# A change to a kernel

A Trainium2 kernel in Tile for eight cores. Each change is traced through the code before it is run; then its result is given, and at the end why.

## The inputs

From the reference program:

~~~python
kernel_name = 'mk_seq_postln_d1_jaxref_r4_01a5a1'
~~~

The reference program's inputs, by name, type and shape, before any split over the cores:

~~~text
L0_attn_x: bfloat16 [8, 512, 256]
L0_attn_Wkqv: bfloat16 [4, 256, 768]
L0_attn_Wm1: bfloat16 [4, 256, 512]
L0_attn_bm1: bfloat16 [4, 512]
L0_attn_Wm2: bfloat16 [4, 256, 256]
L0_attn_bm2: bfloat16 [4, 256]
L0_attn_gn_g: bfloat16 [4, 256]
L0_attn_gn_b: bfloat16 [4, 256]
L0_attn_Wf1: bfloat16 [4, 256, 512]
L0_attn_bf1: bfloat16 [4, 512]
L0_attn_Wf2: bfloat16 [4, 512, 256]
L0_attn_bf2: bfloat16 [4, 256]
L0_attn_ln_g: bfloat16 [4, 256]
L0_attn_ln_b: bfloat16 [4, 256]
L0_ffn_Wr: bfloat16 [256, 8]
L0_ffn_br: bfloat16 [8]
L0_ffn_W1: bfloat16 [8, 256, 1024]
L0_ffn_b1: bfloat16 [8, 1024]
L0_ffn_W2: bfloat16 [8, 1024, 256]
L0_ffn_b2: bfloat16 [8, 256]
~~~

## The kernel

This version passes the check below. Parts that the changes do not touch are left out, as marked.

~~~python
import numpy as np
import concourse.bass as bass
from concourse import mybir
BF = mybir.dt.bfloat16
F32 = mybir.dt.float32
HF = mybir.dt.float16
I32 = mybir.dt.int32
ALU = mybir.AluOpType
ACTF = mybir.ActivationFunctionType
AX = mybir.AxisListType
L, T, D = 4, 512, 256
E, F = 8, 1024
H = 256
QM, QA, QB, QK = 1597263007.0, -3.2380736180447443, 4.713306446460327, 6.127038652446029
QC = QK ** -0.5
def input_shard_spec():
    return {"L0_attn_x": (("core_a", "core_b", "hbm"), None, None)}
def kernel(tc, ins, outs):
    nc = tc.nc
    out = outs[0]
    PE, ACT, DVE, POOL, SP = nc.tensor, nc.scalar, nc.vector, nc.gpsimd, nc.sync
    x_in = ins["L0_attn_x"]
# ... lines 23 to 37 left out
    ):
        def psA(shape, dtype=F32):
            return psp.tile(shape, dtype, tag="pa", name="pa", bufs=4)
        def psB(shape, dtype=F32):
            return psp.tile(shape, dtype, tag="pb", name="pb", bufs=4)
        def rsqrt(vk, n):
            z, w, t, r = (small.tile([128, n], F32, name=f"rq{i}_{n}") for i in range(4))
            DVE.tensor_scalar(z[:].bitcast(I32), vk.bitcast(I32), -0.5, QM, op0=ALU.mult, op1=ALU.add)
            if n == 1:
                DVE.scalar_tensor_tensor(w[:], in0=z[:], scalar=z[:, 0:1], in1=vk, op0=ALU.mult, op1=ALU.mult)
            else:
                DVE.tensor_mul(w[:], z[:], z[:])
                DVE.tensor_mul(w[:], w[:], vk)
            DVE.scalar_tensor_tensor(t[:], in0=w[:], scalar=QA, in1=w[:], op0=ALU.add, op1=ALU.mult)
            i = DVE.scalar_tensor_tensor(r[:], in0=t[:], scalar=QB, in1=z[:], op0=ALU.add, op1=ALU.mult)
            return r, i
        def order(later, earlier):
            tc.add_manual_dep(later.ins, earlier.ins.name, mybir.DependencyInfo(mybir.DependencyClass.NoSync, mybir.DependencyReason.DATA), reason="order")
        pe_order = tc.manual_schedule(engines={mybir.EngineType.PE})
        identf = const.tile([128, 128], F32, name="identf")
        POOL.memset(identf[:], 1.0)
        POOL.affine_select(out=identf[:], in_=identf[:], compare_op=ALU.is_equal, fill=0.0, base=0, pattern=[[-1, 128]], channel_multiplier=1)
        ident = const.tile([128, 128], BF, name="ident")
        DVE.tensor_copy(ident[:], identf[:])
        identh = const.tile([128, 128], HF, name="identh")
        DVE.tensor_copy(identh[:], identf[:])
        mask2 = const.tile([128, H], F32, name="mask2")
# ... lines 65 to 67 left out
        epsc = const.tile([128, 2], F32, name="epsc")
        DVE.memset(epsc[:, 0:1], 0.0)
        DVE.memset(epsc[:, 1:2], 1e-5)
        ones = const.tile([128, 1], HF, name="ones")
        DVE.memset(ones[:], 1.0)
        onesp = const.tile([128, 128], F32, name="onesp")
        DVE.memset(onesp[:], 1.0 / 128.0)
        junk = const.tile([128, 512], BF, name="junk")
        DVE.memset(junk[:], 0.0)
        def warm(n, behind=None, pool=psA):
            p = pool([128, 512])
            for _ in range(n):
                i = PE.matmul(p[:], lhsT=junk[:, 0:128], rhs=junk[:], start=True, stop=True, skip_group_check=True)
                if behind is not None:
                    order(i, behind)
        x0N = const.tile([128, 4, D], BF, name="x0N")
        wsb = {}
        def loadw(name, key, l, cols, kc, eng=SP):
            t = wts.tile([128, kc, cols], BF, name=f"{key}_{l}")
            eng.dma_start(out=t[:], in_=ins["L0_attn_" + name][l].rearrange("(c p) n -> p c n", p=128))
            wsb[key, l] = t
# ... lines 89 to 93 left out
        rowsA = const.tile([80, 128], BF, name="rowsA")
# ... lines 95 to 107 left out
        rn = const.tile([128, 4], F32, name="rn")
        POOL.dma_start(out=rn[:], in_=rn_dram[:])
        lgr = const.tile([128, L, D], BF, name="lgr")
        lbr = const.tile([128, L, D], BF, name="lbr")
# ... lines 112 to 114 left out
        rowsB = const.tile([64, 128], BF, name="rowsB")
# ... lines 116 to 121 left out
        ktab = const.tile([128, 3, 2, 8], F32, name="ktab")
        br_bc = const.tile([128, E], BF, name="br_bc")
        wr_sb = const.tile([128, 2, E], BF, name="wr_sb")
        b2_sb = const.tile([E, D], BF, name="b2_sb")
# ... lines 126 to 131 left out
        for e in range(E):
            t = wts.tile([128, 2, F], BF, name=f"w1_{e}")
            SP.dma_start(out=t[:], in_=W1[e].rearrange("(c p) n -> p c n", p=128))
            w1_sb.append(t)
            t = wts.tile([128, F // 128, D], BF, name=f"w2_{e}")
# ... lines 137 to 141 left out
        x0T = [const.tile([128, 2, H], HF, name=f"x0T{h}") for h in range(2)]
# ... lines 143 to 148 left out
        cols = const.tile([128, 80], F32, name="cols")
        gbf = const.tile([128, 8], F32, name="gbf")
        bf2b = const.tile([128, 8], BF, name="bf2b")
        bm2b = const.tile([128, 8], BF, name="bm2b")
        gnc = const.tile([128, 8], F32, name="gnc")
        def columns():
            pb = psA([128, 128], BF)
            PE.transpose(pb[:, 0:80], rowsA[:], ident[0:80, 0:80])
            DVE.tensor_copy(cols[:], pb[:, 0:80])
            DVE.tensor_add(gbf[:], grp("L0_attn_gn_b"), grp("L0_attn_bf2"))
            DVE.tensor_copy(bf2b[:], grp("L0_attn_bf2"))
            DVE.tensor_copy(bm2b[:], grp("L0_attn_bm2"))
            DVE.tensor_scalar_mul(gnc[:], grp("L0_attn_gn_g"), QC)
        def col(n, l, c, per=2):
            i = off[n] + l * per + c
            return cols[:, i:i + 1]
        def grp(n, cnt=8):
            return cols[:, off[n]:off[n] + cnt]
        x0lb = [const.tile([128, 2, D], HF, name=f"x0lb{h}") for h in range(2)]
# ... lines 168 to 170 left out
        x1N = [const.tile([128, 2, D], HF, name=f"x1N{h}") for h in range(2)]
        def norm_stats(ps, behind=(None, None)):
            s6 = small.tile([128, 2, 6], F32, name="s6")
            m2 = small.tile([128, 2, 2], F32, name="m2")
            for t in range(2):
                i = DVE.bn_stats(s6[:, t, :], ps[t])
                if behind[t] is not None:
                    order(i, behind[t])
                DVE.bn_aggr(m2[:, t, :], s6[:, t, :])
            vk = small.tile([128, 2], F32, name="vk")
            DVE.tensor_scalar(vk[:], m2[:, :, 1], 1e-5, QK, op0=ALU.add, op1=ALU.mult)
            r, i = rsqrt(vk[:], 2)
            return m2, r, i
        x1T = [const.tile([128, 2, H], HF, name=f"x1T{h}") for h in range(2)]
        class Layer:
            def __init__(self, l, xT):
                self.l, self.xT = l, xT
                self.W, self.m1, self.m2, self.f1, self.f2 = (wsb[k, l] for k in ("kqv", "m1", "m2", "f1", "f2"))
                self.kT, self.qT, self.v, self.sd, self.rd, self.rvN, self.rvT, self.u, self.hgb, self.y, self.g, self.nat, self.x = ({} for _ in range(13))
                self.ft, self.ps, self.pm = {}, {}, {}
            def fold_turn(self, parts, pool):
                for i, key in parts:
                    p = pool([128, 2, D], BF)
                    for o in range(2):
                        for c in range(2):
                            PE.transpose(p[:, o, c * 128:(c + 1) * 128], self.W[:, c, i * D + o * 128:i * D + (o + 1) * 128], ident[:])
                    t = act.tile([128, 2, D], BF, name=f"fold{key}", bufs=1)
                    ACT.copy(t[:], p[:])
                    self.ft[key] = t
            def fold_qk(self):
                p = psB([128, 2, D])
                for d in range(2):
                    for o in range(2):
                        PE.matmul(p[:, d, :], lhsT=self.ft["q"][:, o, d * 128:(d + 1) * 128], rhs=self.ft["k"][:, o, :],
                                  start=(o == 0), stop=(o == 1), skip_group_check=True)
                self.A = act.tile([128, 2, D], HF, name="foldA", bufs=2)
                ACT.mul(self.A[:], p[:], 1.0 / 16.0)
            def fold_vm(self):
                ps = []
                for d in range(2):
                    p = psB([128, 2 * D])
                    for o in range(2):
                        PE.matmul(p[:], lhsT=self.ft["v"][:, o, d * 128:(d + 1) * 128], rhs=self.m1[:, o, :], start=(o == 0), stop=(o == 1))
                    ps.append(p)
                self.vm_psum = ps
            def fold_vm_copy(self, after):
                m1 = act.tile([128, 2, 2 * D], HF, name="foldM", bufs=1)
                for d in range(2):
                    order(DVE.tensor_copy(m1[:, d, :], self.vm_psum[d][:]), after)
                self.m1 = m1
            def query(self, h):
                p = psA([128, 2, H])
                for c in range(2):
                    for m in range(2):
                        PE.matmul(p[:, m, :], lhsT=self.A[:, c, m * 128:(m + 1) * 128], rhs=self.xT[h][:, c, :],
                                  start=(c == 0 and m == 0), stop=(c == 1), skip_group_check=True)
                self.qT[h] = act.tile([128, 2, H], HF, name=f"qT{h}", bufs=1)
                (ACT.copy if h else DVE.tensor_copy)(self.qT[h][:], p[:])
            def values(self, h):
                n = act.tile([128, 2, D], HF, name=f"v{h}", bufs=1)
                if h == 0:
                    for t in range(2):
                        POOL.tensor_mul(n[:, t, :], self.nat_in[h][:, t, :], lgr[:, self.l - 1, :])
                        self.v_done = POOL.tensor_add(n[:, t, :], n[:, t, :], lbr[:, self.l - 1, :])
                else:
                    DVE.tensor_mul(n[:], self.nat_in[h][:], lgr[:, self.l - 1:self.l, :].to_broadcast([128, 2, D]))
                    DVE.tensor_add(n[:], n[:], lbr[:, self.l - 1:self.l, :].to_broadcast([128, 2, D]))
                self.v[h] = n
            def kq(self, h):
                for dst, base, nm in ((self.kT, 0, "kT"), (self.qT, 256, "qT")):
                    p = psA([128, 2, H])
                    for m in range(2):
                        for c in range(2):
                            PE.matmul(p[:, m, :], lhsT=self.W[:, c, base + m * 128:base + (m + 1) * 128], rhs=self.xT[h][:, c, :],
                                      start=(c == 0), stop=(c == 1), skip_group_check=True)
                    dst[h] = act.tile([128, 2, H], HF, name=nm + str(h), bufs=1)
                    if base == 0:
                        ACT.copy(dst[h][:], p[:])
                    else:
                        DVE.tensor_scalar_mul(dst[h][:], p[:], 1.0 / 16.0)
            def residual(self, h):
                hg = act.tile([128, 2, H], HF, name=f"hgb{h}", bufs=1)
                for c in range(2):
                    i = POOL.tensor_scalar_add(hg[:, c, :], self.xT[h][:, c, :], gbf[:, self.l * 2 + c:self.l * 2 + c + 1])
                    if self.l:
                        order(i, self.v_done)
                self.hgb[h] = hg
            def diag(self, h):
                p = psA([128, 3, 128])
                for j in range(2):
                    for c in range(2):
                        PE.matmul(p[:, 0:3:2, :] if j == 0 else p[:, 1, :], lhsT=self.kT[h][:, c, j * 128:(j + 1) * 128], rhs=self.qT[h][:, c, j * 128:H],
                                  start=(c == 0), stop=(c == 1), skip_group_check=True)
                s = act.tile([128, 384], HF, name=f"sd{h}", bufs=1)
                DVE.tensor_mul(s[:, 0:H], p[:, 0:2, :].rearrange("p b i -> p (b i)"), mask2[:])
                ACT.copy(s[:, H:384], p[:, 2, :])
                self.sd[h] = s
            def cross(self):
                p = psA([128, 2, H])
                for j in range(2):
                    for c in range(2):
                        PE.matmul(p[:, j, :], lhsT=self.kT[0][:, c, j * 128:(j + 1) * 128], rhs=self.qT[1][:, c, :],
                                  start=(c == 0), stop=(c == 1), skip_group_check=True)
                self.so = act.tile([128, 2, H], HF, name="so", bufs=1)
                ACT.copy(self.so[:, 0, :], p[:, 0, :])
                DVE.tensor_copy(self.so[:, 1, :], p[:, 1, :])
            def vproj(self, h):
                p = psA([128, 2, D])
                for t in range(2):
                    for c in range(2):
                        PE.matmul(p[:, t, :], lhsT=self.xT[h][:, c, t * 128:(t + 1) * 128], rhs=self.W[:, c, 512:768],
                                  start=(c == 0), stop=(c == 1), skip_group_check=True)
                self.v[h] = act.tile([128, 2, D], HF, name=f"v{h}", bufs=1)
                ACT.copy(self.v[h][:], p[:])
            def blocks(self, h, i):
                own = [(self.v[h][:, 0, :], self.sd[h][:, i * H:i * H + 128])]
                if i == 1:
                    own.append((self.v[h][:, 1, :], self.sd[h][:, 128:H]))
                if h == 1:
                    own = [(self.v[0][:, j, :], self.so[:, j, i * 128:i * 128 + 128]) for j in range(2)] + own
                return own
            def denom(self, h):
                p = psB([128, 2])
                for i in range(2):
                    bl = self.blocks(h, i)
                    for k, (_, s) in enumerate(bl):
                        PE.matmul(p[:, i:i + 1], lhsT=s, rhs=ones[:], start=(k == 0), stop=(k == len(bl) - 1), skip_group_check=True)
                r = small.tile([128, 2], F32, name=f"rd{h}")
                DVE.tensor_reduce(out=r[:], in_=p[:].unsqueeze(2), axis=AX.X, op=ALU.add, apply_absolute_value=True)
                DVE.tensor_max(r[:], r[:], rn[:, 2 * h:2 * h + 2])
                DVE.reciprocal(r[:], r[:])
                self.rd[h] = r
            def mix(self, h):
                ps = [psA([128, D])[:] for _ in range(2)]
                n = act.tile([128, 2, D], HF, name=f"rvN{h}", bufs=1)
                for i in range(2):
                    bl = self.blocks(h, i)
                    for k, (v, s) in enumerate(bl):
                        PE.matmul(ps[i], lhsT=s, rhs=v, start=(k == 0), stop=(k == len(bl) - 1), skip_group_check=True)
                for i in range(2):
                    if i == 1:
                        ACT.mul(n[:, i, :], ps[i], self.rd[h][:, i:i + 1])
                    else:
                        DVE.tensor_scalar_mul(n[:, i, :], ps[i], self.rd[h][:, i:i + 1])
                self.rvN[h] = n
            def turn(self, h):
                p = psA([128, 2, H], HF)
                for c in range(2):
                    for t in range(2):
                        PE.transpose(p[:, c, t * 128:(t + 1) * 128], self.rvN[h][:, t, c * 128:(c + 1) * 128], identh[:])
                t = act.tile([128, 2, H], HF, name=f"rvT{h}", bufs=1)
                self.turned = DVE.tensor_copy(t[:], p[:])
                self.rvT[h] = t
            def gated(self, h):
                sg = act.tile([128, 2, H], HF, name=f"sg{h}", bufs=1)
                u = act.tile([128, 2, H], HF, name=f"uT{h}", bufs=1)
                for gate in (1, 0):
                    if gate and h == 0:
                        p = [psB([128, H])[:] for _ in range(2)]
                    else:
                        bank = psB([128, 2, H])
                        p = [bank[:, f, :] for f in range(2)]
                    for f in range(2):
# ... lines 334 to 342 left out
            def gate_mul(self, h):
                p, sg, u = self.gated_in
                for f in range(2):
                    i = DVE.scalar_tensor_tensor(u[:, f, :], in0=p[f], scalar=col("L0_attn_bm1", self.l, f, 4), in1=sg[:, f, :], op0=ALU.add, op1=ALU.mult)
                self.u[h] = u
            def pre_norm(self):
                self.pst = psA([128, 2])
                PE.matmul(self.pst[:], lhsT=onesp[:], rhs=epsc[:], start=True, stop=False)
                self.gall = small.tile([128, 4], F32, name="gall")
                POOL.tensor_copy(self.gall[:, 0:2], gnc[:, self.l * 2:self.l * 2 + 2])
            def proj_bias(self, h):
                if h == 1:
                    bank = psA([128, 2, H])
                    pm = [bank[:, m, :] for m in range(2)]
                else:
                    pm = [psA([128, H])[:] for m in range(2)]
                for m in range(2):
                    b = self.l * 2 + m
                    PE.matmul(pm[m], lhsT=ident[:], rhs=bm2b[:, b:b + 1].to_broadcast([128, H]), start=(m == 0 or h == 0), stop=False, skip_group_check=True)
                self.pm[h] = pm
                if h == 1:
                    self.bank = bank
            def proj(self, h):
                pm = self.pm[h]
                if h == 1:
                    self.st = small.tile([128, 3, 6], F32, name="st")
                for c in range(2):
                    for m in range(2):
                        PE.matmul(pm[m], lhsT=self.m2[:, c, m * 128:(m + 1) * 128], rhs=self.u[h][:, c, :],
                                  start=False, stop=(c == 1), skip_group_check=True)
                if h == 1:
                    DVE.bn_stats(self.st[:, 0, :], self.bank[:].rearrange("p m t -> p (m t)"))
                else:
                    for m in range(2):
                        DVE.bn_stats(self.st[:, 1 + m, :], pm[m])
                self.pm[h] = pm
            def ffn_bias(self):
                self.bfc = const.tile([128, 4], F32, name=f"bfc{self.l}")
                pb = psA([128, 4])
                for f in range(4):
                    for c in range(2):
                        PE.matmul(pb[:, f:f + 1], lhsT=self.f1[:, c, f * 128:(f + 1) * 128], rhs=bf2b[:, self.l * 2 + c:self.l * 2 + c + 1], start=(c == 0), stop=(c == 1), skip_group_check=True)
                o0 = off["L0_attn_bf1"] + self.l * 4
                DVE.tensor_sub(self.bfc[:], cols[:, o0:o0 + 4], pb[:])
            def ffn_pre(self):
                self.pre = [psB([128, 2, H]) for _ in range(2)]
                for c in range(2):
                    for f in range(4):
                        PE.matmul(self.pre[f // 2][:, f % 2, :], lhsT=self.f1[:, c, f * 128:(f + 1) * 128], rhs=self.hgb[0][:, c, :],
                                  start=(c == 0 and f % 2 == 0), stop=False, skip_group_check=True)
            def stats(self):
                mv = small.tile([128, 2], F32, name="mv")
                DVE.bn_aggr(mv[:], self.st[:].rearrange("p a b -> p (a b)"))
                DVE.scalar_tensor_tensor(mv[:, 1:2], in0=mv[:, 0:1], scalar=mv[:, 0:1], in1=mv[:, 1:2], op0=ALU.mult, op1=ALU.add)
                PE.matmul(self.pst[:], lhsT=onesp[:], rhs=mv[:], start=False, stop=True)
            def norm(self):
                mu, ex = self.pst[:, 0:1], self.pst[:, 1:2]
                nv, z, w, t = (small.tile([128, 1], F32, name=f"gn{i}") for i in range(4))
                zz, gr = (small.tile([128, 4], F32, name=f"gz{i}") for i in range(2))
                ga = self.gall
                DVE.tensor_scalar(nv[:], mu, mu, ex, op0=ALU.mult, op1=ALU.subtract)
                DVE.tensor_scalar(ga[:, 2:4], ga[:, 0:2], mu, -1.0, op0=ALU.mult, op1=ALU.mult)
                DVE.tensor_scalar(z[:].bitcast(I32), nv[:].bitcast(I32), -0.5, QM - 2.0 ** 30, op0=ALU.mult, op1=ALU.add)
                DVE.scalar_tensor_tensor(w[:], in0=z[:], scalar=z[:, 0:1], in1=nv[:], op0=ALU.mult, op1=ALU.mult)
                DVE.tensor_scalar_mul(zz[:], ga[:], z[:, 0:1])
                DVE.scalar_tensor_tensor(t[:], in0=w[:], scalar=-QA, in1=w[:], op0=ALU.add, op1=ALU.mult)
                DVE.scalar_tensor_tensor(gr[:], in0=t[:].to_broadcast([128, 4]), scalar=QB, in1=zz[:], op0=ALU.add, op1=ALU.mult)
                yn = {h: act.tile([128, 2, H], HF, name=f"yn{h}", bufs=1) for h in range(2)}
                self.y = {h: act.tile([128, 2, H], HF, name=f"yT{h}", bufs=1) for h in range(2)}
                for h in range(2):
                    DVE.tensor_scalar(yn[h][:, 0, :], self.pm[h][0], gr[:, 0:1], gr[:, 2:3], op0=ALU.mult, op1=ALU.add)
                    ACT.activation(yn[h][:, 1, :], self.pm[h][1], ACTF.Identity, bias=gr[:, 3:4], scale=gr[:, 1:2])
                for m in range(2):
                    i = DVE.tensor_add(self.y[1][:, m, :], yn[1][:, m, :], self.hgb[1][:, m, :])
                self.normed = DVE.tensor_add(self.y[0][:], yn[0][:], self.hgb[0][:])
                order(self.normed, i)
                self.yn = yn
            def ffn_in(self, h):
                g = act.tile([128, 4, H], BF, name=f"gT{h}", tag="g2k", bufs=4)
                ps = self.pre if h == 0 else [psA([128, 2, H]) for _ in range(2)]
                y = self.yn[0] if h == 0 else self.y[1]
                steps = [(c, f) for c in range(2) for f in range(4)] if h == 0 else [(c, f) for f in range(4) for c in range(2)]
                for c, f in steps:
                    PE.matmul(ps[f // 2][:, f % 2, :], lhsT=self.f1[:, c, f * 128:(f + 1) * 128], rhs=y[:, c, :],
                              start=(h == 1 and c == 0 and f % 2 == 0), stop=(c == 1), skip_group_check=True)
                for f in range(4):
                    self.gelu = ACT.activation(g[:, f, :], ps[f // 2][:, f % 2, :], ACTF.Gelu, bias=self.bfc[:, f:f + 1])
                self.g[h] = g
            def ffn_out(self, h):
                ps = []
                for t in range(2):
                    p = psB([128, D])
                    ts = slice(t * 128, (t + 1) * 128)
                    for c in range(2):
                        PE.matmul(p[:, c * 128:(c + 1) * 128], lhsT=self.y[h][:, c, ts], rhs=identh[:], start=(c == 0), stop=False, skip_group_check=True)
                    for k in range(4):
                        PE.matmul(p[:], lhsT=self.g[h][:, k, ts], rhs=self.f2[:, k, :], start=False, stop=(k == 3), skip_group_check=True)
                    ps.append(p[:])
                self.ps[h] = ps
            def layer_norm_all(self):
                s6 = small.tile([128, 4, 6], F32, name="s6a")
                m2 = small.tile([128, 4, 2], F32, name="m2a")
                vk = small.tile([128, 4], F32, name="vka")
                qc = {h: act.tile([128, 2, D], HF, name=f"qc{h}", bufs=1) for h in range(2)}
                rs = []
                for i in range(4):
                    ps = self.ps[i // 2][i % 2]
                    DVE.bn_stats(s6[:, i, :], ps)
                    DVE.bn_aggr(m2[:, i, :], s6[:, i, :])
                    ACT.activation(qc[i // 2][:, i % 2, :], ps, ACTF.Identity, bias=m2[:, i, 0:1], scale=-1.0)
                    if i > 1:
                        a = 0 if i == 2 else 3
                        DVE.tensor_scalar(vk[:, a:i + 1], m2[:, a:i + 1, 1], 1e-5, QK, op0=ALU.add, op1=ALU.mult)
                        r, _ = rsqrt(vk[:, a:i + 1], i + 1 - a)
                        rs += [r[:, j:j + 1] for j in range(i + 1 - a)]
                for h in (1, 0):
                    nat = act.tile([128, 2, D], HF, name=f"xh{h}", bufs=1)
                    for t in range(2):
                        DVE.tensor_scalar(nat[:, t, :], qc[h][:, t, :], rs[2 * h + t], -1.0, op0=ALU.mult, op1=ALU.mult)
                    self.nat[h] = nat
            def layer_norm(self, h):
                ps = self.ps[h]
                m2, rs, i = norm_stats(ps, (self.first, self.first) if h else (None, None))
                nat = act.tile([128, 2, D], HF, name=f"xh{h}", bufs=1)
                nb = small.tile([128, 1], F32, name="nb")
                DVE.scalar_tensor_tensor(nb[:], in0=m2[:, 1, 0:1], scalar=-1.0, in1=rs[:, 1:2], op0=ALU.mult, op1=ALU.mult)
                ACT.activation(nat[:, 1, :], ps[1], ACTF.Identity, bias=nb[:, 0:1], scale=rs[:, 1:2])
                self.first = DVE.tensor_scalar(nat[:, 0, :], ps[0], m2[:, 0, 0:1], rs[:, 0:1], op0=ALU.subtract, op1=ALU.mult)
                if self.l == L - 1:
                    DVE.tensor_mul(nat[:], nat[:], lg3.unsqueeze(1).to_broadcast([128, 2, D]))
                    DVE.tensor_add(nat[:], nat[:], x0lb[h][:])
                    m2, rs, _ = norm_stats([nat[:, t, :] for t in range(2)])
                    for t in range(2):
                        i = DVE.tensor_scalar(x1N[h][:, t, :], nat[:, t, :], m2[:, t, 0:1], rs[:, t:t + 1], op0=ALU.subtract, op1=ALU.mult)
                    nat = x1N[h]
                    self.first = i
                self.nat[h] = nat
            def out(self, h):
                x = act.tile([128, 2, H], HF, name=f"xT{h}") if self.l < L - 1 else x1T[h]
                for c in range(2):
                    pt = psA([128, H], HF)
                    for t in range(2):
                        PE.transpose(pt[:, t * 128:(t + 1) * 128], self.nat[h][:, t, c * 128:(c + 1) * 128], identh[:])
                    if self.l == L - 1:
                        (ACT.copy if c else DVE.tensor_copy)(x[:, c, :], pt[:])
                    elif c:
                        ACT.activation(x[:, c, :], pt[:], ACTF.Identity, bias=col("L0_attn_ln_b", self.l, c), scale=col("L0_attn_ln_g", self.l, c))
                    else:
                        DVE.tensor_scalar(x[:, c, :], pt[:], col("L0_attn_ln_g", self.l, c), col("L0_attn_ln_b", self.l, c), op0=ALU.mult, op1=ALU.add)
                self.x[h] = x
        prev = None
        for l in range(L):
            if l == 0:
                layers = [Layer(i, dict(enumerate(x0T))) for i in range(L)]
                y = layers[0]
                warm(4)
                y.kq(0)
                y.kq(1)
                y.vproj(0)
                y.diag(1)
                y.cross()
                y.vproj(1)
            else:
                y = layers[l]
                prev.out(1)
                prev.out(0)
                y.xT, y.nat_in = prev.x, prev.nat
                for h in range(2):
                    y.kT[h] = y.xT[h]
                y.query(1)
                y.values(0)
                y.query(0)
                y.values(1)
                y.diag(1)
                y.cross()
            y.diag(0)
            y.denom(1)
            y.mix(1)
            y.denom(0)
            y.mix(0)
# ... lines 523 to 525 left out
            for h in range(2):
                y.residual(h)
            nxt = layers[l + 1] if l < L - 1 else None
            if l == 0:
                nxt.fold_turn([(1, "q")], psA)
            y.turn(1)
            y.turn(0)
            if l == 0:
                nxt.fold_turn([(0, "k")], psB)
            y.proj_bias(1)
            y.gated(1)
# ... lines 537 to 540 left out
            y.proj_bias(0)
            y.pre_norm()
            y.proj(0)
            y.ffn_pre()
            order(ACT.preload_act_table(ACTF.Gelu), y.silu)
            if nxt:
                nxt.fold_turn([(2, "v")], psB)
            else:
                warm(4, pool=psB)
            y.stats()
            if l == 0:
                nxt.fold_qk()
            if nxt:
                nxt.fold_vm()
            if l + 2 < L:
                layers[l + 2].fold_turn([(1, "q"), (0, "k")], psB)
            warm(2 if nxt else 6, pool=psB)
            y.norm()
            if nxt:
                nxt.fold_vm_copy(y.normed)
            y.ffn_in(0)
            y.ffn_in(1)
            if l < L - 1:
                order(ACT.preload_act_table(ACTF.Silu), y.gelu)
                y.ffn_out(0)
                y.ffn_out(1)
                y.layer_norm_all()
                nxt.ffn_bias()
                if l + 2 < L:
                    layers[l + 2].fold_qk()
                    warm(6)
                else:
                    warm(8)
            else:
                y.ffn_out(0)
                y.layer_norm(0)
                y.ffn_out(1)
                y.layer_norm(1)
                warm(14)
                y.out(0)
            prev = y
        pb = psA([128, 128], BF)
        PE.transpose(pb[:, 0:64], rowsB[:], ident[0:64, 0:64])
        b1c = const.tile([128, 64], F32, name="b1c")
        DVE.tensor_copy(b1c[:], pb[:, 0:64])
        wrh = const.tile([128, 2, E], BF, name="wrh")
        POOL.tensor_scalar_mul(wrh[:], wr_sb[:], 0.5)
        brh = const.tile([128, 2, E], F32, name="brh")
        POOL.tensor_scalar_mul(brh[:], br_bc[:].unsqueeze(1).to_broadcast([128, 2, E]), 0.5)
        gate = [const.tile([128, 2, E], F32, name=f"gate{h}") for h in range(2)]
        acc = [const.tile([128, 2, D], F32, name=f"acc{h}") for h in range(2)]
        def router(h):
            S = [128, 2, E]
            p = psA(S)
            for t in range(2):
                for c in range(2):
                    PE.matmul(p[:, t, :], lhsT=x1T[h][:, c, t * 128:(t + 1) * 128], rhs=wrh[:, c, :], start=(c == 0), stop=(c == 1), skip_group_check=True)
            X = small.tile([128, 2, 2, E], F32, name="rX", bufs=2)
            DVE.tensor_add(X[:, 0], p[:], brh[:])
            for t in range(2):
                DVE.max(X[:, 1, t, :], X[:, 0, t, :])
            mx = small.tile([128, 2], F32, name="rmx", bufs=2)
            DVE.tensor_copy(mx[:], X[:, 1, :, 0])
            C = small.tile([128, 2, 2, E], F32, name="rC", bufs=2)
# ... lines 605 to 608 left out
            PS = small.tile([128, 2, 2, E], F32, name="rP", bufs=2)
# ... lines 610 to 612 left out
            mean = small.tile(S, F32, name="rmean", bufs=2)
            DVE.tensor_mul(mean[:], PS[:, 0], ktab[:, 0])
            a = small.tile(S, F32, name="ra", bufs=2)
            DVE.scalar_tensor_tensor(a[:], in0=PS[:, 1], scalar=1.0, in1=ktab[:, 1], op0=ALU.subtract, op1=ALU.mult)
            dl = small.tile(S, F32, name="rdl", bufs=2)
# ... lines 618 to 623 left out
            tau = small.tile(S, F32, name="rtau", bufs=2)
            DVE.tensor_sub(tau[:], mean[:], dl[:])
            ok = small.tile(S, F32, name="rok", bufs=2)
            DVE.tensor_tensor(ok[:], tau[:], X[:, 1], op=ALU.is_le)
            DVE.scalar_tensor_tensor(tau[:], in0=tau[:], scalar=1.0, in1=ok[:], op0=ALU.add, op1=ALU.mult)
            taus = small.tile([128, 2], F32, name="rtaus", bufs=2)
            DVE.reduce_max(taus[:], tau[:], axis=AX.X)
            pr = small.tile(S, F32, name="rpr", bufs=2)
            DVE.scalar_tensor_tensor(pr[:], in0=X[:, 0], scalar=1.0, in1=taus[:].unsqueeze(2).to_broadcast(S), op0=ALU.add, op1=ALU.subtract)
            DVE.scalar_tensor_tensor(pr[:], in0=pr[:], scalar=0.0, in1=pr[:], op0=ALU.max, op1=ALU.mult)
            sm = small.tile([128, 2], F32, name="rsm", bufs=2)
# ... lines 635 to 638 left out
            gb = small.tile(S, BF, name="rgb", bufs=2)
            DVE.tensor_copy(gb[:], gate[h][:])
            return gb
        def acc_start(h, gb):
            pt = psA([E, H], BF)
            for t in range(2):
                PE.transpose(pt[:, t * 128:(t + 1) * 128], gb[:, t, :], ident[:])
            gt = small.tile([E, H], BF, name="rgt", bufs=2)
            DVE.tensor_copy(gt[:], pt[:])
            p = psA([128, 2, D])
            for t in range(2):
                PE.matmul(p[:, t, :], lhsT=gt[:, t * 128:(t + 1) * 128], rhs=b2_sb[:], start=True, stop=True, skip_group_check=True)
            DVE.tensor_add(acc[h][:], p[:], x1N[h][:])
        def hidden(e, h, t0, n):
            hT = act.tile([128, F // 128, n], BF, name=f"hT{n}", tag="h4k" if n == 256 else "g2k", bufs=2 if n == 256 else 4)
# ... lines 654 to 669 left out
        def mix_mm(e, h, t0, n, hT):
            k = n // 128
            p = psB([128, k, D])
            for t in range(k):
                for f in range(F // 128):
                    PE.matmul(p[:, t, :], lhsT=hT[:, f, t * 128:(t + 1) * 128], rhs=w2_sb[e][:, f, :],
                              start=(f == 0), stop=(f == 7), skip_group_check=True)
            return p
        def mix_add(e, h, t0, n, p):
            for t in range(n // 128):
                tt = t0 // 128 + t
                DVE.scalar_tensor_tensor(acc[h][:, tt, :], in0=p[:, t, :], scalar=gate[h][:, tt, e:e + 1], in1=acc[h][:, tt, :], op0=ALU.mult, op1=ALU.add)
        groups = [(0, 0, 256), (1, 0, 128), (1, 128, 128)]
        seq = [(g, e) for g in range(3) for e in range(E)]
        every0 = const.tile([128, 8, 2 * D], BF, name="every0")
        def finish(g):
# ... lines 686 to 688 left out
            mine = small.tile([128, k, D], BF, name=f"mine{g}", bufs=1)
            s6 = small.tile([128, k, 6], F32, name=f"fs{k}")
            m2 = small.tile([128, k, 2], F32, name=f"fm{k}")
# ... lines 692 to 694 left out
            vk = small.tile([128, k], F32, name=f"fv{k}")
# ... lines 696 to 699 left out
            ev = every0 if g == 0 else act.tile([128, 8, D], BF, name=f"every{g}", tag="h4k", bufs=2)
# ... lines 701 to 734 left out
~~~

## The check

Each version is built for the chip and then run in the instruction-level simulator with its race detector on. The run must end, and the outputs must be finite and agree with the reference within bounds. A version can fail by a data race, a semaphore race, a deadlock, NaN or inf, wrong values, a read of memory that it has not written, or a refusal by the build. The simulator fills memory that was never written with NaN and refuses most reads of bytes that still belong to an earlier tile. Tile gives a tile its slot at its first write; tiles of one tag take their slots in the order in which the code first writes them, while other ready work may be reordered; a deadlock over slots is found when the kernel is built. The race detector takes semaphore waits and drains, with what follows from them, as order. Queue order serves between TensorE's matmuls and transposes, except in the row-tile case below; on another engine it does not order a compute instruction's write after an earlier compute instruction's read, whatever the distance. It also counts as data races, when nothing orders them, two engines on one PSUM bank and 32-partition quadrant, reads included; two matmuls from different row tiles of one tiling mode into one bank and quadrant; and two Pool instructions in which different Q7 cores both read or both write the same 16 partitions, the cores being counted from each operand's start partition. A wait on an engine's compute instruction covers its earlier compute instructions. Most reads of SBUF or PSUM bytes last written under another tensor's name are refused, padding included.

## Change 1, to the kernel above

~~~diff
--- before.py
+++ after.py
@@ -187,14 +187,14 @@
                 self.l, self.xT = l, xT
                 self.W, self.m1, self.m2, self.f1, self.f2 = (wsb[k, l] for k in ("kqv", "m1", "m2", "f1", "f2"))
                 self.kT, self.qT, self.v, self.sd, self.rd, self.rvN, self.rvT, self.u, self.hgb, self.y, self.g, self.nat, self.x = ({} for _ in range(13))
-                self.ft, self.ps, self.pm = {}, {}, {}
+                self.ft, self.ps, self.pm, self.sb, self.pre = {}, {}, {}, {}, []
             def fold_turn(self, parts, pool):
                 for i, key in parts:
                     p = pool([128, 2, D], BF)
                     for o in range(2):
                         for c in range(2):
                             PE.transpose(p[:, o, c * 128:(c + 1) * 128], self.W[:, c, i * D + o * 128:i * D + (o + 1) * 128], ident[:])
-                    t = act.tile([128, 2, D], BF, name=f"fold{key}", bufs=1)
+                    t = act.tile([128, 2, D], BF, name=f"fold{key}", bufs=2)
                     ACT.copy(t[:], p[:])
                     self.ft[key] = t
             def fold_qk(self):
@@ -219,13 +219,17 @@
                     order(DVE.tensor_copy(m1[:, d, :], self.vm_psum[d][:]), after)
                 self.m1 = m1
             def query(self, h):
-                p = psA([128, 2, H])
+                p = [psA([128, H])[:] for _ in range(2)]
                 for c in range(2):
                     for m in range(2):
-                        PE.matmul(p[:, m, :], lhsT=self.A[:, c, m * 128:(m + 1) * 128], rhs=self.xT[h][:, c, :],
-                                  start=(c == 0 and m == 0), stop=(c == 1), skip_group_check=True)
+                        PE.matmul(p[m], lhsT=self.A[:, c, m * 128:(m + 1) * 128], rhs=self.xT[h][:, c, :],
+                                  start=(c == 0), stop=(c == 1), skip_group_check=True)
                 self.qT[h] = act.tile([128, 2, H], HF, name=f"qT{h}", bufs=1)
-                (ACT.copy if h else DVE.tensor_copy)(self.qT[h][:], p[:])
+                ACT.copy(self.qT[h][:, 0, :], p[0])
+                if h:
+                    self.queried = DVE.tensor_copy(self.qT[h][:, 1, :], p[1])
+                else:
+                    ACT.copy(self.qT[h][:, 1, :], p[1])
             def values(self, h):
                 n = act.tile([128, 2, D], HF, name=f"v{h}", bufs=1)
                 if h == 0:
@@ -233,7 +237,7 @@
                         POOL.tensor_mul(n[:, t, :], self.nat_in[h][:, t, :], lgr[:, self.l - 1, :])
                         self.v_done = POOL.tensor_add(n[:, t, :], n[:, t, :], lbr[:, self.l - 1, :])
                 else:
-                    DVE.tensor_mul(n[:], self.nat_in[h][:], lgr[:, self.l - 1:self.l, :].to_broadcast([128, 2, D]))
+                    order(DVE.tensor_mul(n[:], self.nat_in[h][:], lgr[:, self.l - 1:self.l, :].to_broadcast([128, 2, D])), self.after_x)
                     DVE.tensor_add(n[:], n[:], lbr[:, self.l - 1:self.l, :].to_broadcast([128, 2, D]))
                 self.v[h] = n
             def kq(self, h):
@@ -255,25 +259,34 @@
                     if self.l:
                         order(i, self.v_done)
                 self.hgb[h] = hg
+            def score(self, out, hk, j, hq, a, b):
+                for c in range(2):
+                    PE.matmul(out, lhsT=self.kT[hk][:, c, j * 128:(j + 1) * 128], rhs=self.qT[hq][:, c, a:b],
+                              start=(c == 0), stop=(c == 1), skip_group_check=True)
             def diag(self, h):
-                p = psA([128, 3, 128])
+                p = psA([128, H])
                 for j in range(2):
-                    for c in range(2):
-                        PE.matmul(p[:, 0:3:2, :] if j == 0 else p[:, 1, :], lhsT=self.kT[h][:, c, j * 128:(j + 1) * 128], rhs=self.qT[h][:, c, j * 128:H],
-                                  start=(c == 0), stop=(c == 1), skip_group_check=True)
-                s = act.tile([128, 384], HF, name=f"sd{h}", bufs=1)
-                DVE.tensor_mul(s[:, 0:H], p[:, 0:2, :].rearrange("p b i -> p (b i)"), mask2[:])
-                ACT.copy(s[:, H:384], p[:, 2, :])
-                self.sd[h] = s
-            def cross(self):
-                p = psA([128, 2, H])
-                for j in range(2):
-                    for c in range(2):
-                        PE.matmul(p[:, j, :], lhsT=self.kT[0][:, c, j * 128:(j + 1) * 128], rhs=self.qT[1][:, c, :],
-                                  start=(c == 0), stop=(c == 1), skip_group_check=True)
-                self.so = act.tile([128, 2, H], HF, name="so", bufs=1)
-                ACT.copy(self.so[:, 0, :], p[:, 0, :])
-                DVE.tensor_copy(self.so[:, 1, :], p[:, 1, :])
+                    self.score(p[:, j * 128:(j + 1) * 128], h, j, h, j * 128, (j + 1) * 128)
+                self.sd[h] = act.tile([128, H], HF, name=f"sd{h}", bufs=1)
+                DVE.tensor_mul(self.sd[h][:], p[:], mask2[:])
+            def below(self, h):
+                if h == 0:
+                    p = psB([128, 128])
+                    self.score(p[:], 0, 0, 0, 128, H)
+                    self.sb[0] = act.tile([128, 128], HF, name="sb0", bufs=1)
+                    ACT.copy(self.sb[0][:], p[:])
+                else:
+                    p = psA([128, 384])
+                    self.score(p[:, 0:H], 0, 0, 1, 0, H)
+                    self.score(p[:, H:384], 1, 0, 1, 128, H)
+                    t = act.tile([128, 384], HF, name="sb1", bufs=1)
+                    ACT.copy(t[:], p[:])
+                    p = psA([128, H])
+                    self.score(p[:], 0, 1, 1, 0, H)
+                    u = act.tile([128, H], HF, name="so", bufs=1)
+                    DVE.tensor_copy(u[:], p[:])
+                    self.sb[1] = t[:, H:384]
+                    self.so = [t, u]
             def vproj(self, h):
                 p = psA([128, 2, D])
                 for t in range(2):
@@ -283,11 +296,11 @@
                 self.v[h] = act.tile([128, 2, D], HF, name=f"v{h}", bufs=1)
                 ACT.copy(self.v[h][:], p[:])
             def blocks(self, h, i):
-                own = [(self.v[h][:, 0, :], self.sd[h][:, i * H:i * H + 128])]
+                own = [(self.v[h][:, i, :], self.sd[h][:, i * 128:(i + 1) * 128])]
                 if i == 1:
-                    own.append((self.v[h][:, 1, :], self.sd[h][:, 128:H]))
+                    own.append((self.v[h][:, 0, :], self.sb[h]))
                 if h == 1:
-                    own = [(self.v[0][:, j, :], self.so[:, j, i * 128:i * 128 + 128]) for j in range(2)] + own
+                    own += [(self.v[0][:, j, :], self.so[j][:, i * 128:(i + 1) * 128]) for j in range(2)]
                 return own
             def denom(self, h):
                 p = psB([128, 2])
@@ -384,12 +397,14 @@
                         PE.matmul(pb[:, f:f + 1], lhsT=self.f1[:, c, f * 128:(f + 1) * 128], rhs=bf2b[:, self.l * 2 + c:self.l * 2 + c + 1], start=(c == 0), stop=(c == 1), skip_group_check=True)
                 o0 = off["L0_attn_bf1"] + self.l * 4
                 DVE.tensor_sub(self.bfc[:], cols[:, o0:o0 + 4], pb[:])
-            def ffn_pre(self):
-                self.pre = [psB([128, 2, H]) for _ in range(2)]
+            def ffn_pre(self, i):
+                p = psB([128, 2, H])
                 for c in range(2):
-                    for f in range(4):
-                        PE.matmul(self.pre[f // 2][:, f % 2, :], lhsT=self.f1[:, c, f * 128:(f + 1) * 128], rhs=self.hgb[0][:, c, :],
-                                  start=(c == 0 and f % 2 == 0), stop=False, skip_group_check=True)
+                    for f in range(2):
+                        o0 = (2 * i + f) * 128
+                        PE.matmul(p[:, f, :], lhsT=self.f1[:, c, o0:o0 + 128], rhs=self.hgb[0][:, c, :],
+                                  start=(c == 0 and f == 0), stop=False, skip_group_check=True)
+                self.pre.append(p)
             def stats(self):
                 mv = small.tile([128, 2], F32, name="mv")
                 DVE.bn_aggr(mv[:], self.st[:].rearrange("p a b -> p (a b)"))
@@ -401,21 +416,20 @@
                 zz, gr = (small.tile([128, 4], F32, name=f"gz{i}") for i in range(2))
                 ga = self.gall
                 DVE.tensor_scalar(nv[:], mu, mu, ex, op0=ALU.mult, op1=ALU.subtract)
-                DVE.tensor_scalar(ga[:, 2:4], ga[:, 0:2], mu, -1.0, op0=ALU.mult, op1=ALU.mult)
-                DVE.tensor_scalar(z[:].bitcast(I32), nv[:].bitcast(I32), -0.5, QM - 2.0 ** 30, op0=ALU.mult, op1=ALU.add)
-                DVE.scalar_tensor_tensor(w[:], in0=z[:], scalar=z[:, 0:1], in1=nv[:], op0=ALU.mult, op1=ALU.mult)
-                DVE.tensor_scalar_mul(zz[:], ga[:], z[:, 0:1])
+                i = DVE.tensor_scalar(z[:].bitcast(I32), nv[:].bitcast(I32), -0.5, QM - 2.0 ** 30, op0=ALU.mult, op1=ALU.add)
+                order(DVE.tensor_scalar(ga[:, 2:4], ga[:, 0:2], mu, -1.0, op0=ALU.mult, op1=ALU.mult), i)
+                i = DVE.scalar_tensor_tensor(w[:], in0=z[:], scalar=z[:, 0:1], in1=nv[:], op0=ALU.mult, op1=ALU.mult)
+                order(DVE.tensor_mul(zz[:], ga[:], z[:].to_broadcast([128, 4])), i)
                 DVE.scalar_tensor_tensor(t[:], in0=w[:], scalar=-QA, in1=w[:], op0=ALU.add, op1=ALU.mult)
                 DVE.scalar_tensor_tensor(gr[:], in0=t[:].to_broadcast([128, 4]), scalar=QB, in1=zz[:], op0=ALU.add, op1=ALU.mult)
                 yn = {h: act.tile([128, 2, H], HF, name=f"yn{h}", bufs=1) for h in range(2)}
                 self.y = {h: act.tile([128, 2, H], HF, name=f"yT{h}", bufs=1) for h in range(2)}
-                for h in range(2):
-                    DVE.tensor_scalar(yn[h][:, 0, :], self.pm[h][0], gr[:, 0:1], gr[:, 2:3], op0=ALU.mult, op1=ALU.add)
-                    ACT.activation(yn[h][:, 1, :], self.pm[h][1], ACTF.Identity, bias=gr[:, 3:4], scale=gr[:, 1:2])
+                DVE.tensor_scalar(yn[0][:, 0, :], self.pm[0][0], gr[:, 0:1], gr[:, 2:3], op0=ALU.mult, op1=ALU.add)
+                for h, m in ((0, 1), (1, 0), (1, 1)):
+                    ACT.activation(yn[h][:, m, :], self.pm[h][m], ACTF.Identity, bias=gr[:, 2 + m:3 + m], scale=gr[:, m:m + 1])
                 for m in range(2):
-                    i = DVE.tensor_add(self.y[1][:, m, :], yn[1][:, m, :], self.hgb[1][:, m, :])
-                self.normed = DVE.tensor_add(self.y[0][:], yn[0][:], self.hgb[0][:])
-                order(self.normed, i)
+                    self.normed = DVE.tensor_add(self.y[1][:, m, :], yn[1][:, m, :], self.hgb[1][:, m, :])
+                DVE.tensor_add(self.y[0][:], yn[0][:], self.hgb[0][:])
                 self.yn = yn
             def ffn_in(self, h):
                 g = act.tile([128, 4, H], BF, name=f"gT{h}", tag="g2k", bufs=4)
@@ -453,12 +467,17 @@
                     if i > 1:
                         a = 0 if i == 2 else 3
                         DVE.tensor_scalar(vk[:, a:i + 1], m2[:, a:i + 1, 1], 1e-5, QK, op0=ALU.add, op1=ALU.mult)
-                        r, _ = rsqrt(vk[:, a:i + 1], i + 1 - a)
+                        r, r_end = rsqrt(vk[:, a:i + 1], i + 1 - a)
                         rs += [r[:, j:j + 1] for j in range(i + 1 - a)]
+                last = r_end
                 for h in (1, 0):
                     nat = act.tile([128, 2, D], HF, name=f"xh{h}", bufs=1)
                     for t in range(2):
-                        DVE.tensor_scalar(nat[:, t, :], qc[h][:, t, :], rs[2 * h + t], -1.0, op0=ALU.mult, op1=ALU.mult)
+                        i = DVE.tensor_scalar(nat[:, t, :], qc[h][:, t, :], rs[2 * h + t], -1.0, op0=ALU.mult, op1=ALU.mult)
+                        if (h, t) != (1, 1):
+                            order(i, last)
+                        if h:
+                            last = i
                     self.nat[h] = nat
             def layer_norm(self, h):
                 ps = self.ps[h]
@@ -488,7 +507,7 @@
                     elif c:
                         ACT.activation(x[:, c, :], pt[:], ACTF.Identity, bias=col("L0_attn_ln_b", self.l, c), scale=col("L0_attn_ln_g", self.l, c))
                     else:
-                        DVE.tensor_scalar(x[:, c, :], pt[:], col("L0_attn_ln_g", self.l, c), col("L0_attn_ln_b", self.l, c), op0=ALU.mult, op1=ALU.add)
+                        self.turned_x = DVE.tensor_scalar(x[:, c, :], pt[:], col("L0_attn_ln_g", self.l, c), col("L0_attn_ln_b", self.l, c), op0=ALU.mult, op1=ALU.add)
                 self.x[h] = x
         prev = None
         for l in range(L):
@@ -500,13 +519,13 @@
                 y.kq(1)
                 y.vproj(0)
                 y.diag(1)
-                y.cross()
+                y.below(1)
                 y.vproj(1)
             else:
                 y = layers[l]
                 prev.out(1)
                 prev.out(0)
-                y.xT, y.nat_in = prev.x, prev.nat
+                y.xT, y.nat_in, y.after_x = prev.x, prev.nat, prev.turned_x
                 for h in range(2):
                     y.kT[h] = y.xT[h]
                 y.query(1)
@@ -514,8 +533,9 @@
                 y.query(0)
                 y.values(1)
                 y.diag(1)
-                y.cross()
+                y.below(1)
             y.diag(0)
+            y.below(0)
             y.denom(1)
             y.mix(1)
             y.denom(0)
@@ -541,20 +561,20 @@
             y.proj_bias(0)
             y.pre_norm()
             y.proj(0)
-            y.ffn_pre()
             order(ACT.preload_act_table(ACTF.Gelu), y.silu)
-            if nxt:
-                nxt.fold_turn([(2, "v")], psB)
-            else:
-                warm(4, pool=psB)
-            y.stats()
             if l == 0:
                 nxt.fold_qk()
             if nxt:
-                nxt.fold_vm()
+                nxt.fold_turn([(2, "v")], psB)
             if l + 2 < L:
                 layers[l + 2].fold_turn([(1, "q"), (0, "k")], psB)
-            warm(2 if nxt else 6, pool=psB)
+            y.ffn_pre(0)
+            y.stats()
+            y.ffn_pre(1)
+            if nxt:
+                nxt.fold_vm()
+            else:
+                warm(4, pool=psB)
             y.norm()
             if nxt:
                 nxt.fold_vm_copy(y.normed)
~~~

### Trace

1. Hunks, in order.
 - `__init__`: adds dict `sb` and list `pre`.
 - `fold_turn`: tags foldq, foldk and foldv go to `bufs=2`.
 - `query`: two "pa" banks in place of one; ACT and DVE evacuate them.
 - `values(1)`: an `order` edge to `after_x`.
 - `score`/`diag`/`below`: `cross` goes. `sd` and `so` shrink to [128,256]; new tiles are sb0 and sb1; `below(0)` takes "pb", `below(1)` two "pa".
 - `blocks`: new list of pairs.
 - `ffn_pre(i)`: one "pb" bank per call.
 - `norm`: DVE order, `zz` by tensor_mul, three ACT activations, edges.
 - `layer_norm_all`: edges between the four scalings.
 - `out`: records `turned_x`.
 - Main loop: folds, `ffn_pre`, `stats` and `warm(4, pool=psB)` move; `warm(2 if nxt else 6, pool=psB)` goes.

2. Fold buffers. Does a second slot hide a wrong lifetime? foldq is written by layer 1 (slot 0), layer 2 (slot 1), layer 3 (slot 0). Layer 1's reader, `nxt.fold_qk()`, runs at l=0. Layer 3's write comes at l=1, so the slot is free. foldk goes the same way. foldv has layers 1, 2 and 3, each read by `fold_vm` in the same trip. Each of the three tags grows by 2*256*2 = 1024 bytes, 3 KiB in all. For scores the old total is 2*768 + 1024 = 2560 bytes; the new one is 2*512 + 256 + 768 + 512 = 2560. The full space sum cannot be formed; growth is small.

3. `query`. Each `p[m]` is its own bank; order is c=0 m=0, c=0 m=1, c=1 m=0, c=1 m=1. With `start=(c == 0)` each start clears only its own bank, so the sum of the other m survives. The old form needed one start because of the shared bank, and that sharing is gone. For h=1, ACT reads p[0] and DVE reads p[1]: different banks, so no collision. For h=0 ACT reads both. "pa" has four slots; query(1) and query(0) take four, and each is released by a copy that needs no later PE instruction. `queried` is never read.

4. `values(1)` edge. Who sets `after_x`? `prev.out(1)` then `prev.out(0)` run before `prev.turned_x` is read; at c=0 the `else` branch sets it when l < L-1, and every `prev` here is layer 0, 1 or 2. The edge points from an earlier DVE instruction to a later one, and `turned_x` does not depend on `v`. No cycle.

5. Scores. `diag(h)`: j=0 writes columns 0:128 with keys 0 and queries 0:128; j=1 writes 128:256 with keys 1 and queries 128:256. The old code put exactly these two blocks in `p[:, 0:2, :]` before multiplying by `mask2`, so the halves of the mask still match. Does j=1's start damage j=0? The Trainium skill's PSUM page says `first_mm` clears bits, not data, over the bank. The j=0 sum has already had its c=1 matmul, so nothing remains to add there.

6. `below(1)`. The first bank has columns 0:256 (keys h0 block 0, queries of h1) and 256:384 (keys h1 block 0, queries 128:256 of h1): 384*4 = 1536 bytes, within 2 KiB. The groups run one after the other, and one ACT copy reads all. The second bank has keys h0 block 1, read by DVE alone. The old `cross` had ACT and DVE read one bank; now each bank has one reader. kT[0] exists by then: `kq(0)` at l=0, `y.xT` later.

7. `blocks`. For h=1, i=1 the pairs are v1 block 1 with sd 128:256, v1 block 0 with `sb[1] = t[:, H:384]`, and v0 blocks 0 and 1 with `so[j]` 128:256. `so[0]` is `t`, whose columns 0:256 hold that data. For h=0, i=1: v0 block 1 with sd, v0 block 0 with sb0. The terms equal the old ones in another order. `denom` and `mix` count with `len(bl)`, so start and stop follow.

8. Is sb[0] passed in a legal form? `self.sb[0] = act.tile(...)` stays a tile, and `lhsT=s` gets it without `[:]`, unlike its neighbours. The shape is the wanted [128,128]. Whether the builder takes a bare tile as an operand is not settled by any printed line; it stays as a risk of a build refusal.

9. `below(0)` in "pb". At l≥1 the previous holders are ffn_out's four banks and a fold bank. Their readers, bn_stats and the qc activations, lead to the x that this layer's scores need; the fold bank waits only for `ACT.mul`. The slot therefore comes free. `y.below(0)` precedes `denom(0)`, so sb0 is written before use.

10. "pb" through the moved block at l=0. The gated banks are read to make `u`, which `proj(0)` consumes, so they come free (parts of gated are left out). Then come fold_qk(1), v, q, k: four. pre0 and pre1 reuse slots freed by ACT copies, and vm0 and vm1 take the two others. At `norm`, pre0, pre1, vm0 and vm1 hold all four. Does any PE instruction need a fifth before release? `ffn_in(0)` writes into pre; `ffn_in(1)` takes "pa", freed by the norm's reads; `ffn_out(0)` takes "pb" after gelu and `fold_vm_copy`. The copies wait on `normed`, which needs no "pb". At l=2, v is freed before the last vm. At l=3, `warm(4, pool=psB)` has no reader and needs one slot.

11. "pa" in the same block: bank(1), two for pm[0], one for pst make four, held until `norm`. Calls between `pre_norm` and `norm` use psB only, so nothing blocks on "pa".

12. `ffn_pre(i)`: p holds f = 2i and 2i+1, start only at c=0, f=0; f=1 at c=0 finds cleared bits and overwrites. `ffn_in(0)` indexes `ps[f // 2]` with `pre` of two entries, one list per layer. `stats` writes the pst bank between the calls, a separate bank, so the open groups survive.

13. `norm`. gr columns 0:2 are scales, 2:4 biases; the loop uses `gr[:, 2 + m:3 + m]` and `gr[:, m:m + 1]`, right for m=0 and 1. Both halves of pm[1]'s one bank are now read by ACT alone; pm[0] has separate banks. `zz` multiplies [128,4] by z broadcast, both in SBUF: same values. Its edges follow code order. `normed` is now the m=1 add of y[1]; y[0] is tracked through its own writes and `ffn_out` reads.

14. `layer_norm_all`. `last` starts as `r_end` of the i=3 rsqrt. (1,0) waits for it, (1,1) has it by data, and h=0 waits for (1,1). All edges point backwards in code order, so there is no cycle. `rs` keeps three columns plus one.

15. Weighing. No race, slot cycle or wrong index came out. The riskiest new access is `fold_vm` holding two "pb" banks beside two pre banks; `order(DVE.tensor_copy(...), after)` with `normed` free of "pb" closes it. The bare tile in `blocks` remains the main doubt, a build refusal if anything. The forecast is that the version passes.

Verdict before the run: it passes the check (chance of passing: 82 in 100).

### Result

The version passed the check.

## Why change 1 passed

A near version deadlocked:

~~~text
concourse.bass_interp.DeadlockException: Deadlock detected!
Tile foldq_505 (needed by I-506, InstTensorCopy from kernel.py::198) is waiting for a slot of tag 'foldq' (without tag= or offset=, a tile's tag is its name) of pool 'act' (bufs=1); all of that tag's slots are held by foldq_413.
Tile foldk_512 (needed by I-513, InstTensorCopy from kernel.py::198) is waiting for a slot of tag 'foldk' (without tag= or offset=, a tile's tag is its name) of pool 'act' (bufs=1); all of that tag's slots are held by foldk_434.
[cut]
~~~

From that version to this one:

~~~diff
--- before.py
+++ after.py
@@ -195,5 +195,5 @@
                         for c in range(2):
                             PE.transpose(p[:, o, c * 128:(c + 1) * 128], self.W[:, c, i * D + o * 128:i * D + (o + 1) * 128], ident[:])
-                    t = act.tile([128, 2, D], BF, name=f"fold{key}", bufs=1)
+                    t = act.tile([128, 2, D], BF, name=f"fold{key}", bufs=2)
                     ACT.copy(t[:], p[:])
                     self.ft[key] = t
@@ -563,4 +563,6 @@
             y.proj(0)
             order(ACT.preload_act_table(ACTF.Gelu), y.silu)
+            if l == 0:
+                nxt.fold_qk()
             if nxt:
                 nxt.fold_turn([(2, "v")], psB)
@@ -570,6 +572,4 @@
             y.stats()
             y.ffn_pre(1)
-            if l == 0:
-                nxt.fold_qk()
             if nxt:
                 nxt.fold_vm()
~~~

The easiest place to break is the fold buffers at `l == 0`. Layer 1's foldq and foldk are read only by `nxt.fold_qk()`; layer 2's come from `layers[l + 2].fold_turn([(1, "q"), (0, "k")], psB)`. Two lines keep this right: `name=f"fold{key}", bufs=2` gives layer 2 its own slots, and `nxt.fold_qk()` now stands before the v turn and layer 2's q and k turns.

The near version had neither. Its message says foldq_505 and foldk_512 waited for the single slots held by foldq_413 and foldk_434, with `bufs=1`. By the code, the PE stream, fixed by `tc.manual_schedule`, has the v, q and k turns, `ffn_pre(0)`, `ffn_pre(1)`, then `fold_qk`. The q and k banks wait for `ACT.copy`; pre0 and pre1 are held until `ffn_in(0)`. That makes four "pb" banks, so `fold_qk`, which would release the fold slots, finds none. This bank half is likely, since the message is cut there.

The rule, from the check and the message: a slot comes free only when its holder's readers can run. Each of the two edits alone would probably suffice; not run.

On a chip. No chip run of this version is shown, and a pass in the simulator leaves that open.

The trace in hindsight. Steps 2 and 10 decided it: separate slots for layers 1 and 2, and "pb" banks released by the ACT copies. They were not joined: step 10 does not say that the q and k banks stay held for as long as their copies wait for a fold slot. Step 15 instead named `fold_vm` as riskiest. It is also false in calling that access new: before the change `fold_vm` already held two "pb" banks beside the two pre banks until the norm.

Step 9 is false in "ffn_out's four banks and a fold bank": that is five on `bufs=4`. On entering l = 1 and 2 a fold bank has replaced one of the four; on entering l = 3 there is no fold bank, because `fold_qk` is skipped at l = 2. Its conclusion stands.

The result settles step 8: the bare tile `self.sb[0]` is accepted as `lhsT`. Step 10 rested partly on the left-out lines of `gated`.

To carry over. When a change moves a producer of single-slot tiles ahead of the last reader of the previous holder, follow the PE order and count the PSUM slots that wait on those copies, up to the reader that frees the tile.
